# A change to a kernel

A Trainium2 kernel in raw Bass. Each change is traced through the code before it is run; then its result is given, and at the end why.

## The inputs

The reference program's inputs, by name, type and shape:

~~~text
x: float32 [64, 64, 256]
ctx_2048: float32 [64, 128, 256]
L0_xattn_Wq: float32 [256, 256]
L0_xattn_bq: float32 [256]
L0_xattn_Wkv: float32 [256, 512]
L0_xattn_bkv: float32 [512]
L0_xattn_Wp: float32 [256, 256]
L0_xattn_bp: float32 [256]
L0_attn_Wq: float32 [256, 256]
L0_attn_Wk: float32 [256, 64]
L0_attn_Wv: float32 [256, 64]
L0_attn_Wout: float32 [256, 256]
L0_ffn_gate_w: float32 [8, 256]
L0_ffn_shared_wg: float32 [352, 256]
L0_ffn_shared_wu: float32 [352, 256]
L0_ffn_shared_wd: float32 [256, 352]
L0_ffn_exp_wg: float32 [8, 176, 256]
L0_ffn_exp_wu: float32 [8, 176, 256]
L0_ffn_exp_wd: float32 [8, 256, 176]
~~~

## The kernel

This version passes the check below. Parts that the changes do not touch are left out, as marked.

~~~python
from contextlib import ExitStack
import numpy as np
import concourse.bass as bass
from concourse import mybir
# ... lines 5 to 11 stand in the diff
AX = mybir.AxisListType
P = 128
D = 256
DC = D // P
H = 16
HD = D // H
BANK = 512
ROUND = 12582912.0
# ... lines 20 to 26 stand in the diff
    QT, KT = NT // P, NK // P
    UNITS = H * QT
    CH = 2 * BANK
    NCH = NK // CH
    PARTS = 3
    KR = PARTS * HD
    CG = 4
    TG = 4
    NG = QT // TG
    x_t = a["x"].rearrange("b t d -> (b t) d").rearrange("(n p) d -> p n d", p=P)
    out_t = out.rearrange("b t d -> (b t) d").rearrange("(n p) d -> p n d", p=P)
    kT_d = nc.dram_tensor("keys_transposed", [H * KR, NK], BF16, kind="Internal").ap()
    qT_d = nc.dram_tensor("queries_transposed", [D, NT], BF16, kind="Internal").ap()
    v_d = nc.dram_tensor("value_integers", [H, P, KT * HD], F16, kind="Internal").ap()
    att_d = nc.dram_tensor("attention_outputs", [NG, P, TG, D], F32, kind="Internal").ap()
    top = ExitStack()
    with top:
        def sb(name, shape, dt, ctx=top):
            return ctx.enter_context(nc.sbuf_tensor(name, shape, dt))
# ... lines 46 to 52 left out
        def sem(name, ctx=top):
            return ctx.enter_context(nc.semaphore(name))
# ... lines 55 to 65 left out
        q_step = sb("q_step", [P, UNITS + 2], F32, mid)
# ... lines 67 to 71 left out
        v_f = sb("v_f", [P, KT, D], F32, pre)
# ... lines 73 to 76 left out
        with nc.Block() as block:
            @block.sync
            def _(sp):
                sp.dma_start(x_all[:], x_t).then_inc(s_x, 16)
                for dst, src in ((wkv_sb, a["L0_xattn_Wkv"]), (wq_sb, a["L0_xattn_Wq"]), (wp_sb, a["L0_xattn_Wp"])):
                    sp.dma_start(dst[:], src.rearrange("(c p) n -> p c n", p=P)).then_inc(s_w, 16)
# ... lines 83 to 117 left out
                        nc.vector.reciprocal(rstd[:], std[:])
                    @block.scalar
                    def _(act):
                        act.wait_ge(s_st, 2)
                        nc.scalar.activation(std[:], mean_var[:, :, 1], ACT.Sqrt, bias=eps[:]).then_inc(s_sd, 1)
        layer_norm("query")
        G = 2
        NI = KT // G
        cs = ExitStack()
        cT = [sb(f"cT{i}", [P, DC, G * P], F32, cs) for i in range(2)]
        b_low = sb("b_low", [P, 2 * D], F32, cs)
        b_mid = sb("b_mid", [P, 2 * D], BF16, cs)
        b_parts = sb("b_parts", [P, 2 * D], BF16, cs)
        ones_h = sb("ones_h", [P, P], BF16, cs)
        k_f = [sb(f"k_f{i}", [P, G, D], F32, cs) for i in range(2)]
        k_amax = sb("k_amax", [P, G, H], F32, cs)
        k_st = sb("k_st", [P, G, H], F32, cs)
        k_rst = sb("k_rst", [P, G, H], F32, cs)
        k_a = sb("k_a", [P, G, D], F32, cs)
# ... lines 137 to 143 stand in the diff
        s_bp = sem("bias_parts", cs)
        s_kv = sem("kv_ready", cs)
        s_kc = sem("keys_copied", cs)
        s_vc = sem("values_copied", cs)
        s_kch = sem("key_steps", cs)
        s_kp = sem("key_parts_ready", cs)
        s_ktp = sem("keys_transposed", cs)
        s_kts = sem("keys_transposed_copied", cs)
        s_kst = [sem(f"keys_stored{i}", cs) for i in range(2)]
        START = 2
        def after(it):
            return it + START + 1
        def heads(ap):
            return ap.rearrange("p g (h d) -> p (g h) d", d=HD)
        def spread(ap):
            return ap.rearrange("p g h -> p (g h)").unsqueeze(2).to_broadcast([P, G * H, HD])
        with nc.Block() as block:
            cT_d = a["ctx_T"].rearrange("(c p) n -> p c n", p=P)
            @block.sync
            def _(sp):
                def load(it, i):
                    sp.dma_start(cT[i][:], cT_d[:, :, bass.ds(it * G * P, G * P)]).then_inc(s_c[i], 16)
                load(0, 0)
                load(1, 1)
                with sp.Fori(0, NI // 2 - 1) as k:
                    for i in range(2):
                        it = k * 2 + i
                        sp.wait_ge(s_kv, after(it))
                        load(it + 2, i)
            @block.gpsimd
            def _(pool):
                with pool.Fori(0, NI // 2) as k:
                    for i in range(2):
# ... lines 177 to 183 stand in the diff
            def _(pe):
                pe.sem_inc(s_kv, START)
                pe.sem_inc(s_ktp, START)
                def project(it, k, i):
                    pe.wait_ge(s_c[i], 16 * (k + 1))
                    pe.wait_ge(s_kc, after(it - 2))
                    pe.wait_ge(s_vc, after(it - 2))
                    for g in range(G):
                        nc.tensor.matmul(pKV[i][:, g, :], ones_h[:], b_parts[:], start=True, stop=False)
                        for c in range(DC):
                            mm = nc.tensor.matmul(pKV[i][:, g, :], cT[i][:, c, g * P:(g + 1) * P], wkv_sb[:, c, :],
                                                  start=False, stop=c == DC - 1)
                    mm.then_inc(s_kv, 1)
                def turn(it, i):
                    pe.wait_ge(s_kp, after(it))
                    pe.wait_ge(s_kts, after(it - 2))
                    for g in range(G):
                        flat = k_parts[i][:, g].rearrange("p h r d -> p (h r d)")
                        for c in range(KC):
# ... lines 203 to 207 left out
                project(1, 0, 1)
                with pe.Fori(0, NI // 2 - 1) as k:
                    for i in range(2):
                        turn(k * 2 + i, i)
                        project(k * 2 + i + 2, k + 1, i)
                turn(NI - 2, 0)
                turn(NI - 1, 1)
            @block.scalar
            def _(act):
                act.sem_inc(s_kc, START)
                act.sem_inc(s_vc, START)
                act.sem_inc(s_kts, START)
                def copies(it, i):
                    act.wait_ge(s_kv, after(it))
                    act.wait_ge(s_kp, after(it - 2))
                    nc.scalar.copy(k_f[i][:], pKV[i][:, :, 0:D]).then_inc(s_kc, 1)
                    nc.scalar.copy(v_f[:, bass.ds(it * G, G), :], pKV[i][:, :, D:2 * D]).then_inc(s_vc, 1)
                def evacuate(it, i, stores):
# ... lines 226 to 232 stand in the diff
                for i in range(2):
                    evacuate(i, i, None)
                    copies(i + 2, i)
                with act.Fori(1, NI // 2 - 1) as k:
                    for i in range(2):
                        evacuate(k * 2 + i, i, k)
                        copies(k * 2 + i + 2, i)
                evacuate(NI - 2, 0, NI // 2 - 1)
                evacuate(NI - 1, 1, NI // 2 - 1)
            @block.vector
            def _(dve):
                dve.sem_inc(s_kp, START)
                Q = 32
                nc.vector.memset(ones_h[:], 1.0).then_inc(s_bp, 1)
                nc.vector.memset(b_parts[:], 0.0).then_inc(s_bp, 1)
                nc.vector.tensor_copy(b_mid[:], bkv_sb[:]).then_inc(s_bp, 1)
                dve.wait_ge(s_bp, 3)
                nc.vector.tensor_copy(b_parts[0:Q, :], b_mid[0:Q, :]).then_inc(s_bp, 1)
# ... lines 251 to 257 left out
                def quantise(it, i):
# ... lines 259 to 267 left out
                    link(nc.vector.tensor_scalar(k_st[:], k_amax[:], 1.0 / 127.0, EPS_STEP, ALU.mult, ALU.max))
                    link(nc.vector.reciprocal(k_rst[:], k_st[:]))
                    link(nc.vector.tensor_tensor(heads(k_a[:]), k, spread(k_rst[:]), ALU.mult))
                    link(nc.vector.tensor_scalar(k_b[:], k_a[:], ROUND, ROUND, ALU.add, ALU.subtract))
                    link(nc.vector.tensor_tensor(heads(k_a[:]), heads(k_b[:]), spread(k_st[:]), ALU.mult))
# ... lines 273 to 281 left out
        cs.close()
        NI_Q = QT // G
        qs = ExitStack()
        xn = sb("xn", [P, G, D], F32, qs)
        xT = sb("xT", [P, G, DC, P], F32, qs)
        q_f = sb("q_f", [P, G, D], F32, qs)
        q_amax = sb("q_amax", [P, G, H], F32, qs)
        q_st = sb("q_st", [P, G, H], F32, qs)
        q_rst = sb("q_rst", [P, G, H], F32, qs)
        q_a = sb("q_a", [P, G, D], F32, qs)
        q_int = sb("q_int", [P, G, D], BF16, qs)
        qT_s = sb("qT_s", [P, DC, G, P], BF16, qs)
        pX = ps("pX", [P, G, DC, P], F32, qs)
        pQ = ps("pQ", [P, G, D], F32, qs)
        pQT = ps("pQT", [P, G, DC, P], BF16, qs)
# ... lines 297 to 306 left out
        with nc.Block() as block:
            @block.gpsimd
            def _(pool):
                for it in range(NI_Q):
                    if it > 0:
                        pool.wait_ge(s_xt, it + 1)
                    for g in range(G):
                        t = it * G + g
                        last = nc.gpsimd.tensor_scalar(xn[:, g, :], x_all[:, t, :], mean_var[:, t, 0:1],
                                                       rstd[:, t:t + 1], ALU.subtract, ALU.mult)
                        last.then_inc(s_xn, 1)
            @block.tensor
            def _(pe):
                for s in (s_xt, s_q, s_qtp):
                    pe.sem_inc(s, 1)
                def project(it):
                    pe.wait_ge(s_xn, G * (it + 1))
                    pe.wait_ge(s_xc, it + 1)
                    for g in range(G):
# ... lines 326 to 330 left out
                    for g in range(G):
# ... lines 332 to 336 left out
                def turn(it):
                    pe.wait_ge(s_qi, it + 2)
                    pe.wait_ge(s_qts, it + 1)
                    for g in range(G):
# ... lines 341 to 349 left out
            def _(act):
                for s in (s_xc, s_qc, s_qts):
                    act.sem_inc(s, 1)
                def copies(it):
                    act.wait_ge(s_xt, it + 2)
                    act.wait_ge(s_q, it + 1)
                    nc.scalar.copy(xT[:].rearrange("p g c n -> p (g c n)"),
# ... lines 357 to 359 left out
                    nc.scalar.mul(q_f[:], pQ[:], 1.0 / float(np.sqrt(HD))).then_inc(s_qc, 1)
                def evacuate(it):
                    act.wait_ge(s_qtp, it + 2)
                    act.wait_ge(s_qst, 16 * it)
                    nc.scalar.copy(qT_s[:].rearrange("p c g n -> p g c n"), pQT[:]).then_inc(s_qts, 1)
# ... lines 365 to 372 left out
            def _(dve):
                dve.sem_inc(s_qi, 1)
                with dve.Fori(0, NI_Q) as it:
# ... lines 376 to 383 left out
                    link(nc.vector.tensor_scalar(q_st[:], q_amax[:], 1.0 / 127.0, EPS_STEP, ALU.mult, ALU.max))
                    link(nc.vector.tensor_scalar(q_step[:, 0:UNITS].rearrange("p (h t) -> p t h", h=H)
                                                 [:, bass.ds(it * G, G), :], q_st[:], -1.0, None, ALU.mult))
                    link(nc.vector.reciprocal(q_rst[:], q_st[:]))
                    link(nc.vector.tensor_tensor(heads(q_a[:]), heads(q_f[:]), spread(q_rst[:]), ALU.mult))
# ... lines 389 to 391 left out
            def _(sp):
                with sp.Fori(0, NI_Q) as it:
                    sp.wait_ge(s_qts, it + 2)
                    sp.dma_start(qT_d.rearrange("(c p) n -> p c n", p=P)[:, :, bass.ds(it * G * P, G * P)],
# ... lines 396 to 399 left out
        k_op = [k_area[:, i * NK:(i + 1) * NK] for i in range(2)]
# ... lines 401 to 406 left out
        v_int = sb("v_int", [P, H, KT, HD], F16, vs)
        pV = ps("pV", [P, DC, P], F32, vs)
        pVB = ps("pVB", [P, D], F32, vs)
        s_v = sem("value_steps", vs)
# ... lines 411 to 415 left out
        with nc.Block() as block:
# ... lines 417 to 421 left out
            def _(dve):
                nc.vector.tensor_reduce(v_amax[:], v_f[:].rearrange("p t c -> p c t"), AX.X, ALU.max,
                                        apply_absolute_value=True).then_inc(s_v, 1)
                dve.wait_ge(s_vp, 1)
                nc.vector.tensor_reduce(v_col[:], pV[:], AX.X, ALU.max).then_inc(s_v, 1)
                dve.wait_ge(s_v, 2)
                nc.vector.tensor_scalar(v_step[:], v_col[:], 1.0 / 127.0, EPS_STEP, ALU.mult,
                                        ALU.max).then_inc(s_v, 1)
                dve.wait_ge(s_v, 3)
                for c in range(DC):
                    nc.vector.tensor_scalar(v_diag[:, c, :], ident[:], v_step[:, c:c + 1], None,
                                            ALU.mult).then_inc(s_v, 1)
                    nc.vector.tensor_scalar(wps_sb[:, c, :], wp_sb[:, c, :], v_step[:, c:c + 1], None, ALU.mult)
                dve.wait_ge(s_vp, 2)
                nc.vector.reciprocal(v_rst[:], pVB[:]).then_inc(s_v, 1)
                dve.wait_ge(s_v, 6)
                for b in range(KT // VB):
                    part = v_f[:, b * VB:(b + 1) * VB, :]
                    nc.vector.tensor_tensor(part, part, v_rst[:].unsqueeze(1).to_broadcast([P, VB, D]),
                                            ALU.mult).then_inc(s_vi, 1)
# ... lines 442 to 446 left out
            def _(sp):
                sp.wait_ge(s_vr, KT // VB)
                sp.dma_start(v_d.rearrange("h p n -> p h n"), v_int[:].rearrange("p h k d -> p h (k d)")
                             ).then_inc(s_vd, 16)
                sp.wait_ge(s_vd, 16)
            @block.tensor
            def _(pe):
                pe.wait_ge(s_v, 1)
                for c in range(DC):
                    mm = nc.tensor.transpose(pV[:, c, :], v_amax[:, c * P:(c + 1) * P], ident[:])
                mm.then_inc(s_vp, 1)
                pe.wait_ge(s_v, 5)
                for c in range(DC):
                    mm = nc.tensor.matmul(pVB[:, c * P:(c + 1) * P], ones[:], v_diag[:, c, :], start=True, stop=True)
                mm.then_inc(s_vp, 1)
        vs.close()
        pre.close()
        WIDTH = ((4, 3, 4, 3, 2), (3, 4, 3, 4, 2))
        NM = len(WIDTH[0])
        RING = 2
# ... lines 467 to 476 stand in the diff
        v_st = [sb(f"v_st{i}", [P, KT * HD], F16, xs) for i in range(2)]
# ... lines 478 to 484 stand in the diff
        bias = [sb(f"bias{i}", [P, 1], F32, xs) for i in range(2)]
        e_sum = [sb(f"e_sum{i}", [P, TG, NE], F32, xs) for i in range(2)]
        den = sb("den", [P, TG], F32, xs)
        rden = sb("rden", [P, TG], F32, xs)
        oT = sb("oT", [P, TG, P], F32, xs)
        fold = sb("fold", [P, HD], F32, xs)
        att_g = sb("att_g", [P, TG, D], F32, xs)
        ring = [ps(f"ring{i}", [P, (4 - i) * BANK], F32, xs) for i in range(RING)]
        pO = ps("pO", [P, TG, P], F32, xs)
        s_k = [sem(f"head_keys_loaded{i}", xs) for i in range(2)]
        s_qh = [sem(f"head_queries_loaded{i}", xs) for i in range(2)]
        s_v = [sem(f"head_values_loaded{i}", xs) for i in range(2)]
        s_init = sem("values_padded", xs)
        s_pad = sem("queries_padded", xs)
        s_fold = sem("fold_ready", xs)
        s_st = sem("head_steps_staged", xs)
        s_vo = sem("head_values_staged", xs)
        s_m = sem("scores_ready", xs)
        s_mu = sem("scores_copied", xs)
# ... lines 504 to 509 stand in the diff
        s_den = sem("denominators_ready", xs)
        s_rd = sem("reciprocals_ready", xs)
        s_fin = sem("head_finished", xs)
        s_as = sem("group_stored", xs)
        s_go = sem("transfer_may_begin", xs)
        s_turn = sem("values_may_be_staged", xs)
        def scored(u, j):
            return u * NM + j + 1
        def exped(u, j):
            return u * NE + j + 1
        def ge(e, s, value):
            if not isinstance(value, int) or value > 0:
                e.wait_ge(s, value)
        def slot(u, j):
            return ring[(u * NM + j) % RING]
        def span(par, j):
            at = sum(WIDTH[par][:j]) * BANK
            return at, WIDTH[par][j]
        def to_come(hp, t, ahead):
            return (hp, t + ahead) if t + ahead < TG else (1 - hp, t + ahead - TG)
        def exists(u):
            return not isinstance(u, int) or 0 <= u < UNITS
        with nc.Block() as block:
            @block.sync
            def _(sp):
                def turn(u, t):
                    par = t % 2
# ... lines 537 to 543 stand in the diff
                    turn(t, t)
                with sp.Fori(1, HEADS) as i:
                    for t in range(TG):
                        turn(i * TG + t, t)
            @block.gpsimd
            def _(pool):
                def load_keys(g, h, b):
                    cols = bass.ds(g * TG * P, TG * P)
                    pool.dma_start(k_op[b][0:KR, :], kT_d[h * KR:(h + 1) * KR, :]).then_inc(s_k[b], 16)
                    for r in range(PARTS):
                        pool.dma_start(q_op[b][r * HD:(r + 1) * HD, :], qT_d[h * HD:(h + 1) * HD, cols]
                                       ).then_inc(s_qh[b], 16)
                def load_values(h, b):
                    pool.dma_start(v_st[b][:], v_d[h]).then_inc(s_v[b], 16)
                def stage_steps(g, h):
                    nc.gpsimd.tensor_copy(step[h % 2][:], q_step[:, bass.ds(g * TG + h * QT, TG)]).then_inc(s_st, 1)
# ... lines 560 to 582 stand in the diff
                stage_steps(0, 1)
                pool.wait_ge(s_pad, 2)
                load_keys(0, 0, 0)
                load_values(0, 0)
                load_keys(0, 1, 1)
                load_values(1, 1)
                pool.wait_ge(s_init, 2)
                for b in range(2):
                    pool.wait_ge(s_v[b], 16)
                    stage_values(b)
# ... lines 593 to 609 stand in the diff
            def _(pe):
                def scores(j, b, t):
                    at, width = span(t % 2, j)
                    for n in range(width):
                        mm = nc.tensor.matmul(slot(t, j)[:, n * BANK:(n + 1) * BANK], q_op[b][:, t * P:(t + 1) * P],
# ... lines 615 to 622 stand in the diff
                    for n in range(KT):
                        mm = nc.tensor.matmul(pO[32 * (n % CG):32 * (n % CG) + 32, t, :], v_op[b][:, n, :],
                                              nT[t % 2][:, n, :], start=n < CG, stop=n >= KT - CG)
                    mm.then_inc(s_av, 1)
                def fold_groups(i):
                    pe.wait_ge(s_oc, i + 1)
                    for t in range(TG):
                        mm = nc.tensor.matmul(pO[:, t, 0:HD], oT[:, t, :], fold[:], start=True, stop=True)
                    mm.then_inc(s_of, 1)
                def period(i, hp, t):
                    u = i * TG + t
                    for x in PE_STEPS:
                        if x[0] in "MN":
                            j, ahead = int(x[1]), 1 if x[0] == "M" else 2
                            if exists(u + ahead):
                                b, to = to_come(hp, t, ahead)
                                if x == "N0" and to == 0:
                                    pe.wait_ge(s_k[b], (i + 2 - b) * 8 + 8)
                                    pe.wait_ge(s_qh[b], (i + 2 - b) * 24 + 24)
# ... lines 642 to 652 stand in the diff
                pe.wait_ge(s_k[0], 16)
                pe.wait_ge(s_qh[0], 16 * PARTS)
                for j in range(NM + 2):
                    if j >= RING:
                        pe.wait_ge(s_mu, j + 1 - RING)
                    scores(j % NM, 0, j // NM)
                for hp in range(2):
                    for t in range(TG):
                        period(hp, hp, t)
                with pe.Fori(1, HEADS // 2 - 1) as pair:
                    for hp in range(2):
                        for t in range(TG):
                            period(pair * 2 + hp, hp, t)
# ... lines 666 to 672 stand in the diff
                def copy_scores(u, j, b, t):
                    at, width = span(t % 2, j)
                    first, last = at // EW, (at + width * BANK - 1) // EW
                    if j == 0 or first < last or at % EW == 0:
                        ge(dve, s_eu, exped(u - 2, last))
                    dve.wait_ge(s_m, scored(u, j))
                    nc.vector.tensor_scalar(score[t % 2][:, at:at + width * BANK], slot(t, j)[:, 0:width * BANK],
                                            step[b][:, t:t + 1], None, ALU.mult, ALU.min,
                                            accum_out=m_part[t % 2][:, j:j + 1]).then_inc(s_mu, 1)
                def make_bias(u, par):
                    dve.wait_ge(s_mu, scored(u, NM - 1))
                    nc.vector.tensor_scalar(m_rest[par][:], m_part[par][:], LN255, None, ALU.add, ALU.min,
                                            accum_out=bias[par][:]).then_inc(s_b, 1)
                def denominators(i, b):
                    dve.wait_ge(s_eu, exped(i * TG + TG - 1, NE - 1))
                    ge(dve, s_rd, i)
                    nc.vector.tensor_reduce(den[:], e_sum[b][:], AX.X, ALU.add).then_inc(s_den, 1)
                def invert(i):
                    dve.wait_ge(s_den, i + 1)
                    ge(dve, s_fin, i)
                    nc.vector.reciprocal(rden[:], den[:]).then_inc(s_rd, 1)
                def finish(i, g, h):
                    if h == 0:
                        ge(dve, s_as, g * 16)
                    dve.wait_ge(s_of, i + 1)
                    dve.wait_ge(s_rd, i + 1)
                    nc.vector.tensor_tensor(att_g[:, :, h * HD:(h + 1) * HD], pO[:, :, 0:HD],
                                            rden[:].unsqueeze(2).to_broadcast([P, TG, HD]), ALU.mult).then_inc(s_fin, 1)
                def period(g, h, t):
                    par, hp, i = t % 2, h % 2, g * H + h
                    u = i * TG + t
                    b, t1 = to_come(hp, t, 1)
                    for x in DVE_STEPS:
                        if x in ("D0", "D1", "D2", "D3", "D4"):
                            if exists(u + 1):
                                if x == "D0" and t1 == 0:
                                    dve.wait_ge(s_st, i + 2)
# ... lines 710 to 727 stand in the diff
                for h in range(H):
                    for t in range(TG):
                        period(0, h, t)
                with dve.Fori(1, NG - 1) as g:
                    for h in range(H):
                        for t in range(TG):
                            period(g, h, t)
                for h in range(H):
                    for t in range(TG):
                        period(NG - 1, h, t)
                denominators(HEADS - 1, 1)
                invert(HEADS - 1)
                finish(HEADS - 1, NG - 1, H - 1)
            @block.scalar
            def _(act):
                def exponential(u, i, hp, t, j):
                    par = t % 2
                    if j == 0:
                        act.wait_ge(s_b, u + 1)
                        ge(act, s_av, u - 1)
                        if t == 0:
                            ge(act, s_den, i - 1)
                    nc.scalar.activation(n_op[par][:, j * EW:(j + 1) * EW], score[par][:, j * EW:(j + 1) * EW], ACT.Exp,
                                         bias=bias[par][:], scale=-1.0,
                                         accum_out=e_sum[hp][:, t, j:j + 1]).then_inc(s_eu, 1)
                def copy_products(i):
                    act.wait_ge(s_av, i * TG + TG)
                    ge(act, s_of, i)
                    nc.scalar.copy(oT[:], pO[:]).then_inc(s_oc, 1)
                def period(i, hp, t):
                    for x in ACT_STEPS:
                        if x[0] == "E":
                            exponential(i * TG + t, i, hp, t, int(x[1]))
                        elif t == 1 and exists(i - 1):
                            copy_products(i - 1)
                for hp in range(2):
                    for t in range(TG):
                        period(hp, hp, t)
                with act.Fori(1, HEADS // 2) as pair:
                    for hp in range(2):
                        for t in range(TG):
                            period(pair * 2 + hp, hp, t)
                copy_products(HEADS - 1)
        xs.close()
        pj = ExitStack()
        att = sb("att", [P, NG, TG, D], F32, pj)
# ... lines 774 to 777 left out
        s_g = [sem(f"group_loaded{g}", pj) for g in range(NG)]
# ... lines 779 to 784 left out
        with nc.Block() as block:
            @block.sync
            def _(sp):
                for g in range(NG):
# ... lines 789 to 794 left out
            def _(pe):
                pe.sem_inc(s_at, START)
                pe.sem_inc(s_y, START)
                def turn(t):
                    i = t % 2
                    if t % TG == 0:
                        pe.wait_ge(s_g[t // TG], 16)
                    if t >= 2:
                        pe.wait_ge(s_ac, after(t - 2))
                    for c in range(DC):
                        mm = nc.tensor.transpose(pA[i][:, c, :], att[:, t // TG, t % TG, c * P:(c + 1) * P], ident[:])
# ... lines 806 to 818 left out
            def _(act):
                act.sem_inc(s_ac, START)
                with act.Fori(0, QT // 2) as k:
                    for i in range(2):
# ... lines 823 to 825 left out
                        nc.scalar.copy(aT[i][:], pA[i]).then_inc(s_ac, 1)
            @block.vector
            def _(dve):
                dve.sem_inc(s_r, START)
# ... lines 830 to 878 left out
        with nc.Block() as block:
            @block.sync
            def _(sp):
                at = 0
                for src in (a["L0_attn_Wq"], a["L0_attn_Wk"], a["L0_attn_Wv"]):
                    n = src.shape[1]
                    sp.dma_start(wqkv_sb[:, :, at:at + n], src.rearrange("(c p) n -> p c n", p=P)).then_inc(s_sw, 16)
# ... lines 886 to 890 left out
            def _(pool):
                nc.gpsimd.memset(rms_eps[:], RMS_EPS).then_inc(s_ep, 1)
                for t in range(QT):
                    if t >= 2:
                        pool.wait_ge(s_yt, t - 1)
                    nc.gpsimd.tensor_scalar(y_n[t % 2][:], x_all[:, t, :], mean_var[:, t, 0:1], rstd[:, t:t + 1],
                                            ALU.subtract, ALU.mult).then_inc(s_yn, 1)
# ... lines 898 to 930 left out
            def _(act):
                act.sem_inc(s_yc, 1)
                act.sem_inc(s_sq, 1)
                def copy_tokens(t, i):
                    act.wait_ge(s_yt, t + 1)
                    nc.scalar.copy(yT[i][:], pB[i][:]).then_inc(s_yc, 1)
# ... lines 937 to 954 left out
            def _(dve):
                dve.sem_inc(s_cp, 2 * START)
# ... lines 957 to 965 left out
                for n, width in enumerate((D, KD)):
                    last = nc.vector.tensor_scalar(squares[:, :, n], squares[:, :, n], 1.0 / width, None, ALU.mult)
# ... lines 968 to 972 left out
                nc.vector.tensor_scalar(rms_r[:, :, 0], rms_r[:, :, 0], 1.0 / float(np.sqrt(HD)), None, ALU.mult)
                nc.vector.tensor_tensor(qkv[:, :, D:QK], qkv[:, :, D:QK],
                                        rms_r[:, :, 1:2].to_broadcast([P, QT, KD]), ALU.mult)
# ... lines 976 to 981 left out
        with nc.Block() as block:
# ... lines 983 to 985 left out
            def _(dve):
                for n in range(QT // RT):
                    qk = qkv[:, n * RT:(n + 1) * RT, 0:QK].rearrange("p t (h d) -> p t h d", d=HD)
                    r = rot[n % 2][:].rearrange("p t (h d) -> p t h d", d=HD)
                    for half in range(2):
                        to, frm = slice(half * HH, (half + 1) * HH), slice((1 - half) * HH, (2 - half) * HH)
                        nc.vector.tensor_tensor(r[:, :, :, to], qk[:, :, :, frm],
                                                sin[:, to].unsqueeze(1).unsqueeze(1).to_broadcast(
                                                    [P, RT, QK // HD, HH]), ALU.mult).then_inc(s_ro, 1)
                    dve.wait_ge(s_ro, 2 * n + 2)
                    nc.vector.tensor_tensor(qk, qk, cos.unsqueeze(1).unsqueeze(1).to_broadcast([P, RT, QK // HD, HD]),
                                            ALU.mult).then_inc(s_rc, 1)
# ... lines 998 to 1039 left out
        with nc.Block() as block:
# ... lines 1041 to 1047 left out
            def _(pool):
                pool.sem_inc(s_bd, DC * NB * START)
                for i in range(2):
                    nc.gpsimd.memset(v_bd[i][:], 0.0).then_inc(s_vz, 1)
                def place_keys(t, i):
                    pool.wait_ge(s_qkc, after(t))
                    pool.wait_ge(s_l, after(t - 2))
                    for c in range(DC):
                        for b in range(NB):
                            nc.gpsimd.tensor_tensor(
                                k_bd[i][:, c, b], kT[i][:, c, b * B:(b + 1) * B].unsqueeze(1).to_broadcast([P, HC, B]),
                                head_mask[:].unsqueeze(2).to_broadcast([P, HC, B]), ALU.mult).then_inc(s_bd, 1)
# ... lines 1060 to 1066 left out
            def _(pe):
                for s in (s_qk, s_l, s_pt, s_en, s_et, s_o):
                    pe.sem_inc(s, START)
                def keys(t, i):
                    pe.wait_ge(s_kr, after(t))
                    pe.wait_ge(s_qkc, after(t - 1))
                    for c in range(DC):
                        nc.tensor.transpose(pK[:, 0, c, :], q_s[i][:, c * P:(c + 1) * P], ident[:])
                        mm = nc.tensor.transpose(pK[:, 1, c, :], k_rep[i][:].rearrange("p h d -> p (h d)")
                                                 [:, c * P:(c + 1) * P], ident[:])
                    mm.then_inc(s_qk, 1)
# ... lines 1078 to 1115 left out
                def step(t, i, left):
# ... lines 1117 to 1120 left out
                    if left >= 2:
                        keys(t + 2, i)
                    turn_mixed(t)
                    output(t)
                keys(0, 0)
                keys(1, 1)
# ... lines 1127 to 1129 left out
            def _(act):
                for s in (s_kr, s_qkc, s_p, s_pc, s_ect):
                    act.sem_inc(s, START)
                def gather(t, i):
                    act.wait_ge(s_qk, after(t - 2))
                    nc.scalar.copy(q_s[i][:], qkv[:, bass.ds(t, 1), 0:D].rearrange("p a n -> p (a n)"))
                    k_src = qkv[:, bass.ds(t, 1), D:QK].rearrange("p a (k d) -> p (a k) d", d=HD)
                    nc.scalar.copy(k_rep[i][:].rearrange("p (k g) d -> p k g d", g=GH),
                                   k_src.unsqueeze(2).to_broadcast([P, KH, GH, HD])).then_inc(s_kr, 1)
                def copy_keys(t, i):
# ... lines 1140 to 1142 left out
                    nc.scalar.copy(qT[i][:], pK[:, 0])
                    nc.scalar.copy(kT[i][:], pK[:, 1]).then_inc(s_qkc, 1)
# ... lines 1145 to 1151 left out
                def step(t, i, left):
                    act.wait_ge(s_pt, after(t))
                    act.wait_ge(s_en, after(t - 1))
                    nc.scalar.copy(pT_s[:], pP[:]).then_inc(s_pc, 1)
# ... lines 1156 to 1161 left out
                    nc.scalar.copy(eT[:], pF).then_inc(s_ect, 1)
# ... lines 1163 to 1172 left out
            def _(dve):
                for s, n in ((s_vb, 2 * NB), (s_lm, 1), (s_ls, 1), (s_lc, 2), (s_ec, 1), (s_x2, 1)):
                    dve.sem_inc(s, n * START)
                dve.wait_ge(s_vz, 2)
                def place_values(t, i):
# ... lines 1178 to 1180 left out
                    for b in range(NB):
                        for half in range(2):
                            rows = slice(half * B, (half + 1) * B)
                            src = own if b == half else other
                            nc.vector.tensor_copy(v_bd[i][rows, b, :, half, :], src[rows]).then_inc(s_vb, 1)
# ... lines 1186 to 1193 left out
                def step(t, i, left):
# ... lines 1195 to 1203 left out
                    nc.vector.tensor_tensor(enc[:], pE.rearrange("p (h d) -> p h d", d=HD),
                                            p_rec[:].unsqueeze(2).to_broadcast([P, H, HD]), ALU.mult).then_inc(s_ec, 1)
# ... lines 1206 to 1222 left out
        NE = a["member"].shape[0] // PARTS
        SH = NE - E
# ... lines 1225 to 1234 left out
        member = sb("member", [PARTS * NE, F], BF16, mo)
        wT = sb("wT", [PARTS * NE, QT * P], BF16, mo)
# ... lines 1237 to 1239 left out
        weight = sb("weight", [P, QT, NE], F32, mo)
        r1 = ExitStack()
        z_n = [sb(f"z_n{i}", [P, D], F32, r1) for i in range(2)]
        before = sb("before", [P, E, E], F32, r1)
# ... lines 1244 to 1250 left out
        member_f = sb("member_f", [PARTS * NE, F], F32, r1)
        w_low = sb("w_low", [P, QT, NE], F32, r1)
        w_parts = sb("w_parts", [P, QT, PARTS, NE], BF16, r1)
# ... lines 1254 to 1266 left out
        with nc.Block() as block:
            @block.sync
            def _(sp):
                sp.dma_start(gate_sb[:], a["gate"].rearrange("(c p) n -> p c n", p=P)).then_inc(s_gw, 16)
                for dst, src in ((wg_sb, a["up_gate"]), (wu_sb, a["up"])):
                    sp.dma_start(dst[:], src.rearrange("(c p) n -> p c n", p=P)).then_inc(s_mw, 16)
# ... lines 1273 to 1284 left out
            def _(pe):
# ... lines 1286 to 1306 left out
                for t in range(QT):
                    mm = nc.tensor.transpose(pW[0:PARTS * NE, t * P:(t + 1) * P],
# ... lines 1309 to 1311 left out
            def _(act):
                for t in range(QT):
                    act.wait_ge(s_zt, t + 1)
                    nc.scalar.copy(zT[:, :, t, :], pZ[t % 2][:]).then_inc(s_zc, 1)
# ... lines 1316 to 1318 left out
                nc.scalar.copy(member[:], member_f[:])
                act.wait_ge(s_wt, 1)
                nc.scalar.copy(wT[:, 0:QT * P // 2], pW[0:PARTS * NE, 0:QT * P // 2])
            @block.vector
            def _(dve):
# ... lines 1324 to 1328 left out
                for t in range(QT):
                    if t >= 2:
                        dve.wait_ge(s_zt, t - 1)
                    nc.vector.tensor_scalar(z_n[t % 2][:], x_all[:, t, :], mean_var[:, t, 0:1], rstd[:, t:t + 1],
                                            ALU.subtract, ALU.mult).then_inc(s_zn, 1)
# ... lines 1334 to 1339 left out
                link(nc.vector.tensor_tensor(eq[:], eq[:], before[:].unsqueeze(1).to_broadcast([P, QT, E, E]),
                                             ALU.mult))
# ... lines 1342 to 1344 left out
                link(nc.vector.tensor_tensor(chosen[:], score[:], rank[:], ALU.mult))
# ... lines 1346 to 1348 left out
                link(nc.vector.tensor_tensor(chosen[:], chosen[:], total_r[:].unsqueeze(2).to_broadcast([P, QT, E]),
                                             ALU.mult))
                nc.vector.memset(weight[:, :, 0:SH], 1.0)
                link(nc.vector.tensor_scalar(weight[:, :, SH:NE], chosen[:], SCALE, None, ALU.mult))
# ... lines 1353 to 1358 left out
                nc.vector.tensor_copy(wT[:, QT * P // 2:QT * P], pW[0:PARTS * NE, QT * P // 2:QT * P])
# ... lines 1360 to 1375 left out
        with nc.Block() as block:
            @block.tensor
            def _(pe):
                for s in (s_up, s_d):
                    pe.sem_inc(s, START)
# ... lines 1381 to 1406 left out
            def _(act):
                act.sem_inc(s_si, START)
# ... lines 1409 to 1416 left out
            def _(dve):
                for s in (s_hu, s_h, s_a):
                    dve.sem_inc(s, START)
                def gated(blk, f, i):
                    dve.wait_ge(s_si, after(blk * NF + f))
                    dve.wait_ge(s_h, after(blk * NF + f - 2))
                    nc.vector.tensor_tensor(h_up[i][0:rows[f], :], h_gate[i][0:rows[f], :], pUp[i][0:rows[f], :],
                                            ALU.mult).then_inc(s_hu, 1)
                def weighted(blk, f, i):
                    dve.wait_ge(s_hu, after(blk * NF + f))
                    dve.wait_ge(s_d, after(blk * TB - 1))
                    nc.vector.tensor_tensor(hidden[0:rows[f], f, :], h_up[i][0:rows[f], :], pWt[i][0:rows[f], :],
                                            ALU.mult).then_inc(s_h, 1)
# ... lines 1430 to 1485 left out
~~~

## The check

Each version is built for the chip and then run in the instruction-level simulator with its race detector on. The run must end, and the outputs must be finite and agree with the reference within bounds. A version can fail by a data race, a semaphore race, a deadlock, NaN or inf, wrong values, a read of memory that it has not written, or a refusal by the build. The simulator fills memory that was never written with NaN and refuses most reads of bytes that still belong to an earlier tile.

## Change 1, to the kernel above

~~~diff
--- before.py
+++ after.py
@@ -5,7 +5,7 @@
 F32 = mybir.dt.float32
 BF16 = mybir.dt.bfloat16
 U16 = mybir.dt.uint16
-I32 = mybir.dt.int32
+U8 = mybir.dt.uint8
 F16 = mybir.dt.float16
 ACT = mybir.ActivationFunctionType
 ALU = mybir.AluOpType
@@ -20,7 +20,6 @@
 LN255 = float(np.log(255.0))
 EPS_STEP = 1e-8
 LN_EPS = 1e-5
-UNDO = float(2 ** 24)
 def build(nc, a, out):
     NT = a["x"].shape[0] * a["x"].shape[1]
     NK = a["ctx_T"].shape[1]
@@ -137,7 +136,7 @@
         k_b = sb("k_b", [P, G, D], F32, cs)
         k_parts = [sb(f"k_parts{i}", [P, G, H, PARTS, HD], BF16, cs) for i in range(2)]
         KC = H * KR // P
-        kT_s = [sb(f"kT_s{i}", [P, KC, G, P], BF16, cs) for i in range(2)]
+        kT_s = [sb(f"kT_s{i}", [P, KC, P, G], BF16, cs) for i in range(2)]
         pKV = [ps(f"pKV{i}", [P, G, 2 * D], F32, cs) for i in range(2)]
         pKT = [ps(f"pKT{i}", [P, G, 2 * BANK], BF16, cs) for i in range(2)]
         s_c = [sem(f"ctx_loaded{i}", cs) for i in range(2)]
@@ -177,7 +176,7 @@
                         it = k * 2 + i
                         pool.wait_ge(s_kts, after(it))
                         pool.dma_start(kT_d.rearrange("(c p) n -> p c n", p=P)[:, :, bass.ds(it * G * P, G * P)],
-                                       kT_s[i][:].rearrange("p c g n -> p c (g n)")).then_inc(s_kst[i], 16)
+                                       kT_s[i][:].rearrange("p c n g -> p c (n g)")).then_inc(s_kst[i], 16)
                 for i in range(2):
                     pool.wait_ge(s_kst[i], 16 * (NI // 2))
             @block.tensor
@@ -226,7 +225,7 @@
                     act.wait_ge(s_ktp, after(it))
                     if stores is not None:
                         act.wait_ge(s_kst[i], 16 * stores)
-                    nc.scalar.copy(kT_s[i][:].rearrange("p c g n -> p g c n"),
+                    nc.scalar.copy(kT_s[i][:].rearrange("p c n g -> p g c n"),
                                    pKT[i][:, :, 0:KC * P].rearrange("p g (c n) -> p g c n", n=P)).then_inc(s_kts, 1)
                 copies(0, 0)
                 copies(1, 1)
@@ -467,10 +466,12 @@
         NE = 4
         EW = NK // NE
         EK = KT // NE
+        EP = EK // 2
+        PAIRS = KT // 2
         HEADS = NG * H
-        PE_STEPS = "M2 FOLD M3 M4 AV N0 N1".split()
-        DVE_STEPS = "D0 BIAS DEN D1 INV D2 FIN D3 D4".split()
-        ACT_STEPS = "OC E0 E1 E2 E3".split()
+        PE_STEPS = "M2 M3 AV M4 N0 N1 FOLD".split()
+        DVE_STEPS = "D0 BIAS FIN DEN D1 INV D2 D3 D4".split()
+        ACT_STEPS = "E0 E1 E2 OC E3".split()
         assert NM % RING == 1 and all(sum(w) * BANK == NK for w in WIDTH)
         xs = ExitStack()
         q_op = [sb(f"q_op{i}", [P, TG * P], BF16, xs) for i in range(2)]
@@ -478,7 +479,8 @@
         v_op = [sb(f"v_op{i}", [P, KT, 32], F16, xs) for i in range(2)]
         step = [sb(f"step{i}", [P, TG], F32, xs) for i in range(2)]
         score = [sb(f"scores{i}", [P, NK], F32, xs) for i in range(2)]
-        n_op = [sb(f"n_op{i}", [P, NK], U16, xs) for i in range(2)]
+        n_op = [sb(f"n_op{i}", [P, NK], U8, xs) for i in range(2)]
+        pairs = [sb(f"pairs{i}", [P, PAIRS, P], F16, xs) for i in range(2)]
         nT = [sb(f"nT{i}", [P, KT, P], F16, xs) for i in range(2)]
         m_part = [sb(f"m_part{i}", [P, NM], F32, xs) for i in range(2)]
         m_rest = [sb(f"m_rest{i}", [P, NM], F32, xs) for i in range(2)]
@@ -504,6 +506,7 @@
         s_b = sem("bias_ready", xs)
         s_eu = sem("exp_done", xs)
         s_n = [[sem(f"turned{p}{j}", xs) for j in range(NE)] for p in range(2)]
+        s_un = sem("integers_unpacked", xs)
         s_av = sem("value_product_done", xs)
         s_oc = sem("head_products_copied", xs)
         s_of = sem("head_products_folded", xs)
@@ -537,7 +540,7 @@
                     for j in range(NE):
                         sp.wait_ge(s_eu, exped(u, j))
                         sp.sem_inc(s_go, 1)
-                        sp.dma_start(nT[par][:, j * EK:(j + 1) * EK, :],
+                        sp.dma_start(pairs[par][:, j * EP:(j + 1) * EP, :],
                                      n_op[par][:, j * EW:(j + 1) * EW].bitcast(F16),
                                      transpose=True).then_inc(s_n[par][j], 16)
                 for t in range(TG):
@@ -560,23 +563,46 @@
                 def stage_values(b):
                     nc.gpsimd.tensor_copy(v_op[b][:, :, 0:HD], v_st[b][:].rearrange("p (k d) -> p k d", d=HD)
                                           ).then_inc(s_vo, 1)
-                def head(g, h, i, more):
-                    b = h % 2
-                    pool.wait_ge(s_mu, scored((i - 2) * TG + TG - 1, NM - 1))
-                    stage_steps(g, h)
-                    load_keys(g, h, b)
-                    pool.wait_ge(s_v[b], 16 * (g * (H // 2) + h // 2 + 1))
-                    ge(pool, s_av, (i - 2) * TG + TG)
+                def values(i, b, h, more):
+                    pool.wait_ge(s_v[b], (i + 2 - b) * 8)
+                    ge(pool, s_av, (i - 1) * TG)
                     pool.sem_inc(s_turn, 1)
                     stage_values(b)
                     if more:
                         pool.wait_ge(s_vo, i + 1)
                         pool.sem_inc(s_turn, 1)
                         load_values((h + 2) % H, b)
+                def keys(g, h, i):
+                    pool.wait_ge(s_mu, scored((i - 2) * TG + TG - 1, NM - 1))
+                    stage_steps(g, h)
+                    load_keys(g, h, h % 2)
                 def store(g):
                     pool.wait_ge(s_fin, (g + 1) * H)
                     pool.sem_inc(s_turn, 1)
                     pool.dma_start(att_d[bass.ds(g, 1)].rearrange("a p t d -> (a p) t d"), att_g[:]).then_inc(s_as, 16)
+                def unpack(u, t, j):
+                    par = t % 2
+                    pool.wait_ge(s_n[par][j], (u + 2 - par) * 8)
+                    if j == 0:
+                        ge(pool, s_av, u - 1)
+                    pool.sem_inc(s_turn, 1)
+                    src = pairs[par][:, j * EP:(j + 1) * EP, :].rearrange("p a b -> p (a b)").bitcast(U8).rearrange(
+                        "p (a b c) -> p a c b", c=2, b=P)
+                    nc.gpsimd.tensor_copy(nT[par][:, j * EK:(j + 1) * EK, :].rearrange("p (a c) b -> p a c b", c=2), src
+                                          ).then_inc(s_un, 1)
+                def head(g, h, i):
+                    for t in range(TG):
+                        u = i * TG + t
+                        unpack(u, t, 0)
+                        if t == 3 and exists(u + 2 * TG):
+                            keys(g + (h + 2) // H, (h + 2) % H, i + 2)
+                        unpack(u, t, 1)
+                        if t == 3 and h == 0 and exists(u - H * TG):
+                            store(g - 1)
+                        unpack(u, t, 2)
+                        unpack(u, t, 3)
+                        if t == 1 and (not isinstance(i, int) or 2 <= i + 1 < HEADS):
+                            values(i + 1, (h + 1) % 2, (h + 1) % H, exists(u + 3 * TG))
                 for b in range(2):
                     nc.gpsimd.memset(v_op[b][:], 0.0).then_inc(s_init, 1)
                 stage_steps(0, 0)
@@ -593,17 +619,13 @@
                 for b in range(2):
                     pool.wait_ge(s_vo, b + 1)
                     load_values(2 + b, b)
-                for h in range(2, H):
-                    head(0, h, h, True)
+                for h in range(H):
+                    head(0, h, h)
                 with pool.Fori(1, NG - 1) as g:
                     for h in range(H):
-                        head(g, h, g * H + h, True)
-                        if h == 1:
-                            store(g - 1)
+                        head(g, h, g * H + h)
                 for h in range(H):
-                    head(NG - 1, h, (NG - 1) * H + h, h + 2 < H)
-                    if h == 1:
-                        store(NG - 2)
+                    head(NG - 1, h, (NG - 1) * H + h)
                 store(NG - 1)
                 pool.wait_ge(s_as, 16 * NG)
             @block.tensor
@@ -615,8 +637,7 @@
                                               k_op[b][:, at + n * BANK:at + (n + 1) * BANK], start=True, stop=True)
                     mm.then_inc(s_m, 1)
                 def value_product(u, i, b, t):
-                    for j in range(NE):
-                        pe.wait_ge(s_n[t % 2][j], (u + 2 - t % 2) * 8)
+                    pe.wait_ge(s_un, (u + 1) * NE)
                     if t == 0:
                         pe.wait_ge(s_vo, i + 1)
                         ge(pe, s_fin, i)
@@ -642,11 +663,11 @@
                                 pe.wait_ge(s_mu, scored(u + ahead, j - RING))
                                 scores(j, b, to)
                         elif x == "AV":
-                            if exists(u - 1):
-                                if t > 0:
-                                    value_product(u - 1, i, hp, t - 1)
+                            if exists(u - 2):
+                                if t > 1:
+                                    value_product(u - 2, i, hp, t - 2)
                                 else:
-                                    value_product(u - 1, i - 1, 1 - hp, TG - 1)
+                                    value_product(u - 2, i - 1, 1 - hp, t - 2 + TG)
                         elif t == 1 and exists(i - 1):
                             fold_groups(i - 1)
                 pe.wait_ge(s_fold, CG)
@@ -666,7 +687,8 @@
                 for hp in range(2):
                     for t in range(TG):
                         period(HEADS - 2 + hp, hp, t)
-                value_product(UNITS - 1, HEADS - 1, 1, TG - 1)
+                for t in range(TG - 2, TG):
+                    value_product(UNITS - TG + t, HEADS - 1, 1, t)
                 fold_groups(HEADS - 1)
             @block.vector
             def _(dve):
@@ -710,18 +732,18 @@
                                 copy_scores(u + 1, int(x[1]), b, t1)
                         elif x == "BIAS":
                             make_bias(u, par)
-                        elif t == 1 and exists(i - 1):
+                        elif t == 1 and exists(i - 1) and x != "FIN":
                             if x == "DEN":
                                 denominators(i - 1, 1 - hp)
                             elif x == "INV":
                                 invert(i - 1)
-                            else:
-                                finish(i - 1, g, (h - 1) % H)
+                        elif t == 2 and exists(i - 1) and x == "FIN":
+                            finish(i - 1, g, (h - 1) % H)
                 for i in range(2):
                     nc.vector.memset(q_op[i][:].bitcast(F32), 0.0).then_inc(s_pad, 1)
                 for g in range(CG):
                     nc.vector.tensor_scalar(fold[32 * g:32 * g + 32, :], ident[32 * g:32 * g + 32, 32 * g:32 * g + HD],
-                                            UNDO, None, ALU.mult).then_inc(s_fold, 1)
+                                            1.0, None, ALU.mult).then_inc(s_fold, 1)
                 dve.wait_ge(s_st, 1)
                 for j in range(NM):
                     copy_scores(0, j, 0, 0)
~~~

### Trace

1. Hunks in order.
- Names: `I32` becomes `U8`; `UNDO` goes.
- `kT_s` becomes `[P, KC, P, G]`; its store and its ScalarE copy follow.
- `EP` and `PAIRS` appear; the three step lists are reordered.
- `n_op` becomes U8, `pairs` and `s_un` are new. The SP transpose writes `pairs`.
- Pool: `head` now calls `values`, `keys`, `unpack` and `store`, starting at head 0.
- PE: `value_product` waits on `s_un`, lags by two units and has a two-unit tail.
- DVE: `finish` moves to t = 2; `fold` is scaled by 1.0.

2. Shapes. `WIDTH` sums to 16 banks, so NK = 8192, KT = 64, EW = 2048, EK = 16, EP = 8, PAIRS = 32. `n_op` shrinks by 8192 bytes per buffer; each `pairs` takes 32·128·2 = 8192. Net growth is nil.

3. Does the key order still match the values? The copy puts key token it·256 + g·128 + n at column it·256 + 2n + g. Queries see only permuted columns. The F16 view makes bytes 2m and 2m+1 one element, so element it·128 + n holds tokens (g=0, n) and (g=1, n). The transpose of 1024 elements gives `pairs[n, a, query]` with a = it. `unpack` views this as `(a b c) -> p a c b`, c being the byte, and writes tile 2a + c, which is it·G + g. `v_f[:, bass.ds(it * G, G), :]` has the same tile order. The permutation is undone exactly.

4. Scale. Before, integers read as F16 bits were subnormals n·2⁻²⁴, hence `UNDO`. `tensor_copy` from U8 to F16 now converts values, and 0..255 is exact in F16. `fold` with 1.0 agrees. `LN255` caps the exponential near 255, so the U8 range holds.

5. Operands of `unpack`. The source has free dims a (step 256 bytes), c (step 1), b (step 2), and the output is SBUF F16. GpSimd touches no PSUM and each partition stays on its own Q7 core. A 1-byte dtype may start anywhere. The transpose is issued on SP, 2-byte, into SBUF, 128 partitions: the Trainium skill's conditions for the DMA transpose are met. All transposes remain on one SP stream.

6. Is a NaN made on the way? A byte 255 in the odd position makes an F16 pattern 0xFFxx, a NaN pattern, and every row's maximum is 255, so such patterns occur. The transfer keeps source and destination F16, so it casts nothing; the reader is `.bitcast(U8)`, so no arithmetic meets the F16 value. Whether the simulator objects to such bits inside a transfer is not shown. This stays the one open risk.

7. Semaphore values of `unpack`. `(u + 2 - par) * 8`: u = 0 gives 16, u = 1 gives 16, u = 2 gives 32, u = 3 gives 32. Each is the full count of the DMAs so far on `s_n[par][j]`. The PE wait `(u + 1) * NE` is 4 for u = 0, and four unpacks per unit increment it.

8. Can transpose u overwrite `pairs[par]` before unpack u-2 reads it? SP waits only `s_eu`. E0(u) waits `s_av` >= u-1, meaning AV(u-2) finished, and AV(u-2) waits `s_un` >= (u-1)·4, all unpacks of u-2. Ordered. The same chain covers `n_op`, since those unpacks waited for their transposes. `nT[par]` is guarded by `ge(pool, s_av, u - 1)`: AV(u-2) has read it.

9. Does E0(u) waiting on AV(u-2), now in PE period u, close a cycle? Before AV stand M2 and M3 of unit u+1, needing `s_mu` for (u+1, 0) and (u+1, 1), DVE's D0 and D1 in period u. Of the exponentials, these wait on those of u-1 only. Between them come BIAS(u), needing scores of u, FIN and DEN. DEN at t = 1 needs exponentials of u-2. No edge runs back to E0(u).

10. FOLD, t = 1 of head i. ACT `copy_products(i - 1)` after E2 waits `s_av` >= 4i; unit 4i-1 is AV in PE period 4i+1, ahead of FOLD. FOLD waits `s_oc` >= i. N0 and N1 before it need D3 and D4 of DVE period t = 1, none of which waits on FOLD, because FIN is now at t = 2. FIN waits `s_of` >= i and `s_rd` >= i; INV ran at t = 1.

11. `pO`. AV for t = 0 of head i falls in PE period t = 2 and waits `s_fin` >= i. FIN precedes D1 in that DVE period and M3 waits for D1, so the wait is met and ordered. AV of t = 2 and 3 fall in the next head's periods 0 and 1 (`t - 2 + TG`), before the copy. ACT's copy and PE's fold are separated by `s_oc`, and DVE's read from later AV by `s_fin`. No bank conflict.

12. `keys`, head 0, t = 3: waits `scored(3, 4)`, already met since E0(3) needed bias(3). It loads head 2 into buffer 0, whose last scores are copied. `s_st` becomes 3 and DVE head 2 waits i + 2 with i = 1: 3. In the last group `exists(u + 2 * TG)` stops it after H-3.

13. `values`, i = 2, b = 0: `s_v[0]` >= 32, from loads 0 and 2. i = 3, b = 1: 32 likewise. `s_av` >= (i-1)·4 frees `v_op[b]` from head i-2. It is called at t = 1 of head i-1, after unpack of unit 4(i-1)+1; the needed AV uses unit 4(i-1)-1, already unpacked. `s_vo` reaches i+1, as PE waits. `more` needs i+2 < HEADS in this numbering, which `exists(u + 3 * TG)` gives.

14. `store(g-1)` runs at head 0 of g, t = 3, after unpack 1; it needs `s_fin` = 16g, produced by FIN at t = 2 before BIAS of t = 3. `finish` for h = 0 waits `s_as` >= 16g at head 1, t = 2. The pool does not wait on that. The middle trip is the same with symbolic g.

15. Tail. PE's last period does unit UNITS-3; the loop over t = 2, 3 does UNITS-2 and UNITS-1, then folds after ACT's last copy. DVE's tail finishes, then `store(NG - 1)`. Complete.

16. Removed names `I32` and `UNDO`: no printed line uses them after the change; the omitted lines cannot be checked.

17. Weighing. Layout, scale, counts, lags and tails agree. The riskiest new access is the transpose into `pairs`, closed by E0's `ge(act, s_av, u - 1)` together with `pe.wait_ge(s_un, (u + 1) * NE)`. The NaN bit patterns of step 6 are the remaining doubt, with no printed line that turns them into a fault. The forecast is a pass.

Verdict before the run: it passes the check (chance of passing: 60 in 100).

### Result

The version produced NaN or inf.

~~~text
NonfiniteError: n_op0 has 3 nan elements, 0.002288818359375%
~~~

## Trying a fix

Step 6 found it: byte pairs become NaN patterns under `n_op[par][:, j * EW:(j + 1) * EW].bitcast(F16)`. Three elements at 0.002288818359375% means 131072, or 128 by 1024: one F16 quarter of `n_op0`. A repair must carry the same two bytes as integers at both ends.

~~~diff
--- before.py
+++ after.py
@@ -481,5 +481,5 @@
         score = [sb(f"scores{i}", [P, NK], F32, xs) for i in range(2)]
         n_op = [sb(f"n_op{i}", [P, NK], U8, xs) for i in range(2)]
-        pairs = [sb(f"pairs{i}", [P, PAIRS, P], F16, xs) for i in range(2)]
+        pairs = [sb(f"pairs{i}", [P, PAIRS, P], U16, xs) for i in range(2)]
         nT = [sb(f"nT{i}", [P, KT, P], F16, xs) for i in range(2)]
         m_part = [sb(f"m_part{i}", [P, NM], F32, xs) for i in range(2)]
@@ -542,5 +542,5 @@
                         sp.sem_inc(s_go, 1)
                         sp.dma_start(pairs[par][:, j * EP:(j + 1) * EP, :],
-                                     n_op[par][:, j * EW:(j + 1) * EW].bitcast(F16),
+                                     n_op[par][:, j * EW:(j + 1) * EW].bitcast(U16),
                                      transpose=True).then_inc(s_n[par][j], 16)
                 for t in range(TG):
~~~

An integer element has no NaN pattern, and source and destination both become `U16`, so nothing is cast. `unpack` still reads the bytes through `.bitcast(U8)`, and sizes, counts and order stay. The main risk is the dtype: the Trainium skill's DMA page names bf16 and fp16 for the transpose, so the build may refuse `U16`. A later fault may also have been hidden, since the run stopped at an early transfer. A pass is somewhat more likely than not. Chance of passing: 68 in 100.

The patched version passed the check.

The pass confirms that `U16` at both ends quiets the finite check and that the build accepts this dtype for the transpose; the patched version was not run on a chip. The same bytes move as before, so the program does the same, and no overlap or part of the change is given up. "A repair must carry the same two bytes as integers" is too strong: integers kept below 124 would form no NaN either, at a loss of range.

## Why change 1 failed

The stated check's "NaN or inf" decides the case, and the message shows it applied to the tile `n_op0`, not only to the outputs. Before the change the same F16 view lay over `U16` storage: one integer of 0 to 255 per element, an F16 subnormal or zero, never NaN. On a chip the move should be harmless: the Trainium skill's DMA page describes the transpose as reordering, with casts only between different dtypes.

The trace in hindsight. Step 6 reached the place and let it go: "Whether the simulator objects to such bits inside a transfer is not shown." It counted on no arithmetic meeting the F16 value, although the stated failures list "NaN or inf" without limiting it to arithmetic, and the transfer's own operand is typed F16. Step 17 then weighed the patterns as doubt and forecast a pass.

Step 6 is right about 0xFFxx but names no other pattern: high bytes 124 to 127 and 252 to 254 also give a NaN, or an inf where the remaining ten bits are zero. Step 4 had noted the old subnormals without asking what the same F16 view means once two integers share an element. Step 5 checked the transpose's queue, element width, destination and partitions, and not the values its elements can hold. The layout of step 3, the semaphore values of step 7 and the ordering of step 8 hold, and the patched version keeps them.

To carry over. When packed integers are moved under a float view, work out which byte pairs spell NaN or inf in that dtype, and count the transfer's operands among the places a finite check looks; an integer view of the same width avoids it.
